# A change to a kernel

A Trainium2 kernel in raw Bass. Each change is traced through the code before it is run; then its result is given, and at the end why.

## The inputs

From the reference program:

~~~python
kernel_name = 'mk_vit_tower_d1_tok_img1024_r4_5d6909'
~~~

The reference program's inputs, by name, type and shape:

~~~text
x: float32 [16, 3, 96, 96]
L0_tok_W: float32 [768, 256]
L0_tok_b: float32 [256]
L0_tok_class_token: float32 [1, 1, 256]
L0_tok_pos_emb: float32 [1, 37, 256]
L0_attn_w_qkv: float32 [256, 768]
L0_attn_w_o: float32 [256, 256]
L0_ffn_w_queries: float32 [256, 256]
L0_ffn_keys: float32 [4, 128, 2, 32]
L0_ffn_down_embed: float32 [4096, 256]
L0_ffn_up_embed: float32 [4096, 256]
L0_ffn_w_gate: float32 [512, 256]
L0_ffn_w_up: float32 [512, 256]
L0_ffn_w_down: float32 [256, 512]
~~~

## The kernel

This version passes the check below. Parts that the changes do not touch are left out, as marked.

~~~python
import concourse.bass as bass
from concourse import mybir
from contextlib import ExitStack
F32 = mybir.dt.float32
F16 = mybir.dt.float16
F32R = mybir.dt.float32r
BF16 = mybir.dt.bfloat16
U32 = mybir.dt.uint32
ALU = mybir.AluOpType
ACT = mybir.ActivationFunctionType
AX = mybir.AxisListType
B, CIN, IMG, PATCH = 16, 3, 96, 16
SIDE = IMG // PATCH
D = 256
S = SIDE * SIDE + 1
T = B * S
KC_TOK = CIN * PATCH * PATCH // 128
DC = D // 128
H, DK = 16, 16
HP = 128 // DK
PER = 111 // S
GROUPS = [(b, min(PER, B - b)) for b in range(0, B, PER)]
ROWS = PER * S
FULL = B // PER
LEFT = B - FULL * PER
PAIRS = H // 2
FH, NK, FN, TOPK = 4, 128, 32, 8
SLOTS = FH * TOPK
E = 4096
EX = E // NK
INTER = 512
IC = INTER // 128
Q = 4
TT = 32
TILES = -(-T // 128)
TP = TILES * 128
BANK = 512
HALF = T // 2
ACT_HEADS = (1, 3, 5)
POOL_HEADS = (0, 2, 4)
SEGS = [4, 4, 6, 6, 12]
ROUND = 8
RING = 4
EPS = 1e-5
WSCALE = float(2 ** 14)
NEG = -1e30
C_ID = 0
C_COS = C_ID + 128
C_SIN = C_COS + S
C_CAUSAL = C_SIN + S
C_HEAD = C_CAUSAL + S
C_PAR = C_HEAD + HP
C_IOTA = C_PAR + 2 * DK
C_ALL = C_IOTA + 128
def valid(j):
    return min(TT, (T - j * 128) // Q)
def vit_tower(nc, x, w_tok, b_tok, cls_tok, pos, w_qkv, w_o, w_queries, keys, down_e, up_e,
              w_gate, w_up, w_down, consts, out):
    ctx = ExitStack()
    with ctx:
        def sb(name, shape, dt=F32):
            return ctx.enter_context(nc.sbuf_tensor(name, shape, dt))
        def sem(name):
            return ctx.enter_context(nc.semaphore(name))
        con = sb("con", [128, C_ALL])
        ident = con[:, C_ID:C_ID + 128]
        ident_h = sb("ident_h", [128, 128], BF16)
        ident_r = sb("ident_r", [128, 128], F32R)
        causal_h = sb("causal_h", [128, S], BF16)
        slot_a_words = RING * 2 * Q * EX * ROUND // 2
        w_words = DC * D + 2 * FH * NK + 2 * DC * INTER + 2 * TP
        late = sb("late", [128, max(slot_a_words, w_words)])
        A = late[:, 0:slot_a_words].bitcast(F16).rearrange("p (i a q x t) -> p i a q x t", i=RING, a=2, q=Q, x=EX)
        w_at = [0]
        def late_part(*dims):
            width = dims[0] * dims[1]
            w_at[0] += width
            return late[:, w_at[0] - width:w_at[0]].rearrange("p (a b) -> p a b", a=dims[0])
        wqT = late_part(DC, D)
        keysBD = late_part(2, FH * NK).rearrange("p a (h k) -> p a h k", h=FH)
        gateT = late_part(DC, INTER)
        upT = late_part(DC, INTER)
        qT = late_part(2, TP)
        downT = sb("downT", [128, IC, D])
        ue = sb("ue", [128, EX, D])
        rows = sb("rows", [128, TILES * D])
        hnT = rows[:, 0:DC * T].rearrange("p (k t) -> p k t", k=DC)
        resid = rows[:, :].rearrange("p (j d) -> p j d", j=TILES)
        actT = sb("actT", [128, IC, T])
        de = sb("de", [128, 2, 2, D])
        de_hi = sb("de_hi", [128, 2, 2, D], F32R)
        de_lo = sb("de_lo", [128, 2, 2, D], F32R)
        deT = sb("deT", [128, 3, 2, DC, 128], F32R)
        hn_hi = sb("hn_hi", [128, DC, T], F32R)
        hn_lo = sb("hn_lo", [128, DC, T], F32R)
        big = sb("big", [128, EX * T])
        sil = big[:, :].rearrange("p (e t) -> p e t", e=EX)
        at = 0
        def part(width):
            nonlocal at
            at += width
            assert at <= EX * T
            return big[:, at - width:at]
        tok_words = CIN * PATCH * IMG + KC_TOK * (T + D)
        early = part(tok_words)
        x_sb = early[:, 0:CIN * PATCH * IMG].rearrange("p (c r w) -> p c r w", c=CIN, r=PATCH)
        patchT = early[:, CIN * PATCH * IMG:tok_words - KC_TOK * D].rearrange("p (k t) -> p k t", k=KC_TOK)
        wtok = early[:, tok_words - KC_TOK * D:tok_words].rearrange("p (k n) -> p k n", k=KC_TOK)
        kexp = early[:, 0:2 * B * HP * S].rearrange("p (a b h s) -> p a b h s", a=2, b=B, h=HP)
        slot_words = max(14 * D, RING * ROUND * 128 // 2)
        slots = sb("slots", [128, slot_words])
        slots_h = slots[:, :].bitcast(F16)
        R = slots_h[:, 0:RING * ROUND * 128].rearrange("p (i y t) -> p i y t", i=RING, y=128)
        nat = slots[:, 0:14 * D].rearrange("p (a n) -> p a n", n=D)
        wq_nat, gate_nat, up_nat = nat[:, 0:2, :], nat[:, 2:6, :], nat[:, 6:10, :]
        down_nat = slots[:, 10 * D:14 * D].rearrange("p (a n) -> p a n", a=2)
        vT = slots[:, DC * T:3 * DC * T].rearrange("p (k b two s) -> p k b two s", k=DC, b=B, two=2)
        ue_flat = ue[:, :, :].rearrange("p e n -> p (e n)")
        qpad = ue_flat[:, 0:2 * PER * (FULL * ROWS + S)].rearrange("p (a x) -> p a x", a=2)
        vblk = ue_flat[:, 2 * PER * (FULL * ROWS + S):2 * PER * (FULL * ROWS + S) + B * D].rearrange("p (b c) -> p b c", b=B)
        x_re = ue_flat[:, 2 * PER * (FULL * ROWS + S):2 * PER * (FULL * ROWS + S) + CIN * PATCH * IMG].rearrange(
            "p (c w n) -> p c w n", c=CIN, w=SIDE)
        xnT = actT[:, :, :].rearrange("p c t -> p (c t)")[:, 0:DC * T].rearrange("p (k t) -> p k t", k=DC)
        wqkv = part(DC * 3 * D).rearrange("p (k n) -> p k n", k=DC)
        q_left = part(2 * LEFT * S).rearrange("p (a s) -> p a s", a=2)
        wo = part(DC * D).rearrange("p (k n) -> p k n", k=DC)
        posful = part(D)
        addend = part(D)
        h = part(len(GROUPS) * D).rearrange("p (g n) -> p g n", n=D)
        keys_nat = part(FH * 2 * FN).rearrange("p (a h n) -> p a h n", h=FH, a=2)
        pr = part(2 * H * S).rearrange("p (g h s) -> p g h s", g=2, h=H)
        pT = part(2 * PAIRS * ROWS).rearrange("p (g c r) -> p g c r", g=2, c=PAIRS)
        rot_at = at - 2 * H * S - 2 * PAIRS * ROWS
        rot = big[:, rot_at:rot_at + 4 * T].rearrange("p (i t) -> p i t", i=4)
        oT = part(2 * 2 * ROWS).rearrange("p (g a r) -> p g a r", g=2, a=2)
        xn = sb("xn", [128, 2, D])
        stats = sb("stats", [128, 6])
        mv = sb("mv", [128, 2])
        rs = sb("rs", [128, 1])
        veps, nhalf = sb("veps", [128, 1]), sb("nhalf", [128, 1])
        red = sb("red", [128, 3, H])
        top = sb("top", [128, 2, FH, TOPK])
        topi = sb("topi", [128, 2, FH, TOPK], U32)
        topf = sb("topf", [128, 2, FH, TOPK])
        cand = sb("cand", [128, FH, TOPK, TOPK])
        best = sb("best", [128, FH, TOPK])
        besti = sb("besti", [128, FH, TOPK], U32)
        sel = sb("sel", [128, 2, FH, TOPK], U32)
        self_ = sb("self_", [128, 2, FH, TOPK])
        pick = sb("pick", [128, 2, FH, TOPK])
        oneh = sb("oneh", [128, FH, TOPK, TOPK])
        iota_rep = sb("iota_rep", [128, 128, ROUND], F16)
        over = sb("over", [128, FH, TOPK])
        ex = sb("ex", [128, TILES, FH, TOPK])
        den = sb("den", [128, TILES, FH])
        pack = sb("pack", [128, TILES, 4, SLOTS], F16)
        packT = sb("packT", [128, TILES, 4, TT], F16)
        eqx = sb("eqx", [128, 2, EX, ROUND], F16)
        fin = xn
        sg = slots[:, 0:T]
        kT = slots[:, 0:DC * T].rearrange("p (a t) -> p a t", a=DC)
        ps = ctx.enter_context(nc.psum_tensor("ps", [128, 8, 512], F32))
        def flat(bank, width):
            return ps[:, bank:bank + 2, :].rearrange("p a c -> p (a c)")[:, 0:width]
        def halves(tile):
            return tile.rearrange("p (a t) -> p a t", a=2)
        h_dram = nc.dram_tensor("h_scratch", (T, D), F32, kind="Internal").ap()
        ld_con, ld_wtok, ld_pos, ld_bias = sem("ld_con"), sem("ld_wtok"), sem("ld_pos"), sem("ld_bias")
        ld_x = [sem(f"ld_x{c}") for c in range(CIN)]
        ld_qkv, ld_wo, ld_nat, ld_ue = sem("ld_qkv"), sem("ld_wo"), sem("ld_nat"), sem("ld_ue")
        ld_de = [sem("ld_de0"), sem("ld_de1")]
        ld_res, st_h = sem("ld_res"), sem("st_h")
        st_out = [sem("st_out0"), sem("st_out1")]
        var_ready, rstd_ready = sem("var_ready"), sem("rstd_ready")
        dve_chain, act_chain, pool_chain = sem("dve_chain"), sem("act_chain"), sem("pool_chain")
        s_const, s_zero = sem("s_const"), sem("s_zero")
        ld_gated, pe_gated, act_gated = sem("ld_gated"), sem("pe_gated"), sem("act_gated")
        pe_nat, act_nat, re_dve, re_act = sem("pe_nat"), sem("act_nat"), sem("re_dve"), sem("re_act")
        pe_patch, patch_dve, patch_act = sem("pe_patch"), sem("patch_dve"), sem("patch_act")
        pe_emb, xn_ready, pe_xn, xnT_ready = sem("pe_emb"), sem("xn_ready"), sem("pe_xn"), sem("xnT_ready")
        kexp_pool, q_ready, pe_qk, rope_done, kT_ready, kexp_dve, kexp_act = (
            sem("kexp_pool"), sem("q_ready"), sem("pe_qk"), sem("rope_done"), sem("kT_ready"), sem("kexp_dve"), sem("kexp_act"))
        pe_vT, vT_ready, pe_v, v_dve, v_act = sem("pe_vT"), sem("vT_ready"), sem("pe_v"), sem("v_dve"), sem("v_act")
        pe_sc, sc_sub, exp_done, prob_ready = sem("pe_sc"), sem("sc_sub"), sem("exp_done"), sem("prob_ready")
        pe_pT, pT_ready, pe_o, oT_ready, pe_wo = (
            sem("pe_pT"), sem("pT_ready"), sem("pe_o"), sem("oT_ready"), sem("pe_wo"))
        hn_ready, pe_hn, hnT_ready, hn_lo_ready, h_ready = (
            sem("hn_ready"), sem("pe_hn"), sem("hnT_ready"), sem("hn_lo_ready"), sem("h_ready"))
# ... lines 189 to 191 left out
        split_ready = sem("split_ready")
        pe_deT, deT_ready, pe_s, sil_ready = sem("pe_deT"), sem("deT_ready"), sem("pe_s"), sem("sil_ready")
        lg_ready, lg_exp, slots_ready = sem("lg_ready"), sem("lg_exp"), sem("slots_ready")
        eqx_ready, a_pool = sem("eqx_ready"), sem("a_pool")
        pe_p, g_ready, pe_out, fin_ready = sem("pe_p"), sem("g_ready"), sem("pe_out"), sem("fin_ready")
        rounds = [(j, t0, min(ROUND, valid(j) - t0)) for j in range(TILES) for t0 in range(0, valid(j), ROUND)]
        POOL_Q = 2
        NG = len(GROUPS)
        def weigh(engine, i, q):
            j, t0, w = rounds[i]
            own = slice(SLOTS * q, SLOTS * (q + 1))
            return engine.tensor_tensor(
                A[own, i % RING, :, q, :, 0:w],
                eqx[own, i % 2, :, 0:w].unsqueeze(1).broadcast_to([SLOTS, 2, EX, w]),
                packT[own, j, 2:4, t0:t0 + w].unsqueeze(2).broadcast_to([SLOTS, 2, EX, w]), ALU.mult)
        NG_BANKS = 6
        def load_experts(queue, e2):
            queue.dma_start(de[:, e2 % 2, :, :],
                            down_e[e2 * 256:(e2 + 1) * 256, :].rearrange("(a p) n -> p a n", p=128)
                            ).then_inc(ld_de[e2 % 2], 16)
        def load_pixels(queue, c):
            queue.dma_start(x_sb[0:SIDE * B, c].rearrange("p a w -> p (a w)"),
                            x[:, c, :, :].rearrange("b (r a) w -> r b (a w)", r=SIDE)).then_inc(ld_x[c], 16)
        block = ctx.enter_context(nc.Block())
        @block.sync
        def _(sp):
# ... lines 218 to 249 left out
            sp.wait_ge(st_h, 16 * NG)
            sp.wait_ge(pe_s, EX)
            for j in range(TILES):
                r = Q * valid(j)
                sp.dma_start(resid[0:r, j, :], h_dram[j * 128:j * 128 + r, :]).then_inc(ld_res, 16)
            for j in range(TILES):
                r = Q * valid(j)
                sp.wait_ge(fin_ready, j + 1)
                sp.dma_start(out[j * 128:j * 128 + r, :], fin[0:r, j % 2, :]).then_inc(st_out[j % 2], 16)
            for i in range(2):
                sp.wait_ge(st_out[i], 16 * len(range(i, TILES, 2)))
        @block.gpsimd
        def _(pool):
# ... lines 263 to 265 left out
            nc.gpsimd.memset(keysBD[:, :, :, :], 0.0).then_inc(s_zero, 1)
            nc.gpsimd.memset(qT[:, :, (TILES - 1) * 128:TP], 0.0).then_inc(s_zero, 1)
            def rstd(i, gi):
                r = GROUPS[gi][1] * S
                pool.wait_ge(var_ready, i + 1)
                nc.gpsimd.tensor_scalar(veps[0:r, :], mv[0:r, 1:2], EPS, None, ALU.add).then_inc(pool_chain, 1)
                pool.wait_ge(pool_chain, i + 2)
                nc.gpsimd.tensor_tensor(rs[0:r, :], veps[0:r, :], nhalf[0:r, :], ALU.pow).then_inc(rstd_ready, 1)
# ... lines 274 to 281 left out
            for i in range(EX // 2):
# ... lines 283 to 285 left out
                if i >= EX // 2 - 2:
                    pool.wait_ge(pe_sim, 2 * TILES)
                    pool.wait_ge(pe_gu, IC)
                    w = slot_a_words // 2
# ... lines 290 to 303 left out
        def _(act):
# ... lines 305 to 307 left out
            act.wait_ge(ld_con, 16)
            nc.scalar.copy(ident_h[:, :], ident).then_inc(s_const, 1)
            nc.scalar.copy(ident_r[:, :], ident).then_inc(s_const, 1)
            nc.scalar.copy(causal_h[:, :], con[:, C_CAUSAL:C_CAUSAL + S]).then_inc(s_const, 1)
            act.wait_ge(ld_x[CIN - 1], 16)
            for w in range(SIDE):
                nc.scalar.copy(x_re[0:SIDE * B, CIN - 1, w, :].rearrange("p (r n) -> p r n", r=PATCH),
                               x_sb[0:SIDE * B, CIN - 1, :, w * PATCH:(w + 1) * PATCH]).then_inc(re_act, 1)
            act.wait_ge(s_zero, 1)
            for u in range(1, 2 * KC_TOK, 2):
# ... lines 318 to 320 left out
                dst = dst.rearrange("p b (r c) -> p c r b", c=SIDE)[:, 3 * half:3 * half + 3]
                nc.scalar.copy(dst, ps[:, u % 4, 0:3 * SIDE * B].rearrange("p (c r b) -> p c r b", c=3, b=B)
                               ).then_inc(patch_act, 1)
            nc.scalar.copy(iota_rep[:, :, :], con[:, C_IOTA:C_IOTA + 128].unsqueeze(2).broadcast_to([128, 128, ROUND])
                           ).then_inc(s_const, 1)
            def xn_copy(gi):
                b0, n = GROUPS[gi]
                act.wait_ge(pe_xn, gi + 1)
                r = n * S
                nc.scalar.copy(xnT[:, :, b0 * S:b0 * S + r],
                               ps[:, 6 + gi % 2, 0:2 * r].rearrange("p (k t) -> p k t", k=2)).then_inc(xnT_ready, 1)
            for gi in range(NG - 2):
                xn_copy(gi)
            act.wait_ge(pe_nat, 1)
            nc.scalar.copy(wqT[:, :, :].rearrange("p k (a b) -> p (k a) b", a=2),
                           ps[:, 4, :].rearrange("p (a b) -> p a b", a=4)).then_inc(act_nat, 1)
            xn_copy(NG - 2)
            act.wait_ge(pe_nat, 2)
            act.wait_ge(s_zero, 3)
            for hh in range(FH):
                nc.scalar.copy(keysBD[32 * hh:32 * hh + 32, :, hh, :],
                               ps[32 * hh:32 * hh + 32, 5, 0:256].rearrange("p (a b) -> p a b", a=2)
                               ).then_inc(act_nat, 1)
            xn_copy(NG - 1)
            def gated_copy(u):
                act.wait_ge(pe_gated, u + 1)
                src = ps[:, u % 2, :].rearrange("p (a b) -> p a b", a=4)
                if u < 4:
                    dst = (gateT, upT)[u // 2][:, u % 2, :].rearrange("p (a b) -> p a b", a=4)
                else:
                    dst = downT[:, 2 * (u - 4):2 * (u - 4) + 2, :].rearrange("p k (a b) -> p (k a) b", a=2)
                nc.scalar.copy(dst, src).then_inc(act_gated, 1)
            def spread(a):
                act.wait_ge(kT_ready, 2 * (a + 1))
                for hh in ACT_HEADS:
                    nc.scalar.mul(kexp[:, a, :, hh, :], kT[:, a, :].rearrange("p (b s) -> p b s", s=S),
                                  con[:, C_HEAD + hh:C_HEAD + hh + 1]).then_inc(kexp_act, 1)
            spread(0)
            for c in range(DC):
                act.wait_ge(pe_vT, c + 1)
                src = ps[:, 2 * c:2 * c + 2, 0:HALF].rearrange("p a (b s) -> p a b s", s=S)
                for i in range(2):
                    nc.scalar.copy(vT[:, c, :, i, :].rearrange("p (a b) s -> p a b s", a=2), src
                                   ).then_inc(vT_ready, 1)
            spread(1)
            def values(u):
                act.wait_ge(pe_v, u + 1)
                for e in range(2):
                    nc.scalar.mul(
                        vblk[0:2 * S, 2 * u:2 * u + 2, :].rearrange("p b (c e d) -> p (b c) e d", e=2, d=DK)[:, :, e],
                        ps[0:2 * S, 2 + u % 6, :].rearrange("p (c e d) -> p c e d", e=2, d=DK)[:, :, e],
                        con[0:2 * S, C_PAR + e * DK:C_PAR + e * DK + 1]).then_inc(v_act, 1)
            def exponentials(gi):
                r = GROUPS[gi][1] * S
                act.wait_ge(sc_sub, gi + 1)
                nc.scalar.activation(pr[0:r, gi % 2], pr[0:r, gi % 2], ACT.Exp,
                                     scale=DK ** -0.5).then_inc(exp_done, 1)
            def hn_copy(gi):
                b0, n = GROUPS[gi]
                r = n * S
                act.wait_ge(pe_hn, gi + 1)
                for dst in (hnT, hn_hi):
                    nc.scalar.copy(dst[:, :, b0 * S:b0 * S + r],
                                   ps[:, 7, 0:2 * r].rearrange("p (k t) -> p k t", k=2)).then_inc(hnT_ready, 1)
            values(1)
            values(3)
            exponentials(0)
            values(5)
            values(7)
            exponentials(1)
            for gi, (b0, n) in enumerate(GROUPS):
                r = n * S
                act.wait_ge(pe_pT, gi + 1)
                if gi >= 2:
                    act.wait_ge(pe_o, gi - 1)
                nc.scalar.copy(pT[0:2 * S, gi % 2, :, 0:r].rearrange("p (a c) r -> p a c r", a=2),
                               ps[0:2 * S, 2:4, 0:4 * r].rearrange("p a (c r) -> p a c r", c=4)
                               ).then_inc(pT_ready, 1)
                if gi >= NG - 2:
                    gated_copy(3 * (gi - NG + 2))
                act.wait_ge(pe_o, gi + 1)
                if gi >= 2:
                    act.wait_ge(pe_wo, gi - 1)
                nc.scalar.copy(oT[:, gi % 2, :, 0:r],
                               ps[:, 4, 0:256].rearrange("p (a r) -> p a r", a=2)[:, :, 0:r]).then_inc(oT_ready, 1)
                if gi >= NG - 2:
                    gated_copy(3 * (gi - NG + 2) + 1)
                if gi >= 1:
                    hn_copy(gi - 1)
                if gi >= NG - 2:
                    gated_copy(3 * (gi - NG + 2) + 2)
                if gi + 2 < NG:
                    exponentials(gi + 2)
            def deT_copy(e):
                act.wait_ge(pe_deT, e + 1)
                if e >= 3:
                    act.wait_ge(pe_s, e - 2)
                nc.scalar.copy(deT[:, e % 3], ps[:, e % 2, :].bitcast(F32R)
                               .rearrange("p (i k y) -> p i k y", i=2, k=DC)).then_inc(deT_ready, 1)
            deT_copy(0)
            deT_copy(1)
            hn_copy(NG - 1)
            act.wait_ge(s_zero, 4)
            for p in range(2):
                act.wait_ge(pe_q, p + 1)
                nc.scalar.copy(qT[:, p, 0:BANK], ps[:, 2 + 2 * p, :]).then_inc(qT_ready, 1)
                nc.scalar.copy(qT[:, p, BANK:TP].rearrange("p (q t) -> p q t", q=Q)[:, :, 0:valid(TILES - 1)],
                               ps[:, 3 + 2 * p, 0:T - BANK].rearrange("p (q t) -> p q t", q=Q)).then_inc(qT_ready, 1)
            e = 0
            act.wait_ge(st_h, 16 * NG)
            for j, seg in enumerate(SEGS):
                for i in range(seg):
                    if j == TILES - 1 and i == 5:
                        act.wait_ge(lg_ready, TILES)
                        nc.scalar.activation(ex[:, :, :, :], ex[:, :, :, :], ACT.Exp).then_inc(lg_exp, 1)
                    if e + 2 < EX:
                        deT_copy(e + 2)
                    act.wait_ge(pe_s, e + 1)
                    nc.scalar.activation(halves(sil[:, e, :]), ps[:, 2 + 2 * (e % 2):4 + 2 * (e % 2), 0:HALF], ACT.Silu).then_inc(sil_ready, 1)
                    e += 1
                if j < IC:
                    act.wait_ge(pe_gate, j + 1)
                    if j >= 1:
                        act.wait_ge(gu_done, j)
                    nc.scalar.activation(halves(sg), ps[:, 2:4, 0:HALF], ACT.Silu).then_inc(gate_act, 1)
        @block.vector
        def _(dve):
            counts, newest = {}, []
            def chain(ins, then=dve_chain):
                counts[then] = counts.get(then, 0) + 1
                ins.then_inc(then, 1)
                newest[:] = [(then, counts[then])]
            def behind():
                dve.wait_ge(*newest[0])
            norms = [0]
            def norm(rows, src, dst, then):
                norms[0] += 1
                behind()
                chain(nc.vector.bn_stats(stats[0:rows, :], src))
                behind()
                chain(nc.vector.bn_aggr(mv[0:rows, :], stats[0:rows, :]), var_ready)
                dve.wait_ge(rstd_ready, norms[0])
                behind()
                chain(nc.vector.tensor_scalar(dst, src, mv[0:rows, 0:1], rs[0:rows, :],
                                              ALU.subtract, ALU.mult), then)
            for c in range(CIN - 1):
                dve.wait_ge(ld_x[c], 16)
                for w in range(SIDE):
                    chain(nc.vector.tensor_copy(x_re[0:SIDE * B, c, w, :].rearrange("p (r n) -> p r n", r=PATCH),
                                                x_sb[0:SIDE * B, c, :, w * PATCH:(w + 1) * PATCH]), re_dve)
            dve.wait_ge(s_zero, 1)
            for u in range(0, 2 * KC_TOK, 2):
                dve.wait_ge(pe_patch, u + 1)
                kc = u // 2
                dst = patchT[:, kc, :].rearrange("p (b s) -> p b s", s=S)[:, :, 1:]
                dst = dst.rearrange("p b (r c) -> p c r b", c=SIDE)[:, 0:3]
                chain(nc.vector.tensor_copy(dst, ps[:, u % 4, 0:3 * SIDE * B]
                                            .rearrange("p (c r b) -> p c r b", c=3, b=B)), patch_dve)
            dve.wait_ge(ld_pos, 16 * 2)
            chain(nc.vector.tensor_tensor(posful[0:ROWS, :], posful[0:ROWS, :], addend[0:ROWS, :], ALU.add))
            for gi, (b0, n) in enumerate(GROUPS):
                r = n * S
                dve.wait_ge(pe_emb, gi + 1)
                behind()
                chain(nc.vector.tensor_tensor(h[0:r, gi, :], ps[0:r, (4 + gi) % NG_BANKS, 0:D], posful[0:r, :], ALU.add))
                if gi >= 2:
                    dve.wait_ge(pe_xn, gi - 1)
                norm(r, h[0:r, gi, :], xn[0:r, gi % 2, :], xn_ready)
            cosb = con[:, C_COS:C_COS + S].unsqueeze(1).unsqueeze(1).broadcast_to([128, 2, B // 2, S])
            sinb = con[:, C_SIN:C_SIN + S].unsqueeze(1).unsqueeze(1).broadcast_to([128, 2, B // 2, S])
            def rotate(t):
                dve.wait_ge(pe_qk, t + 1)
                for i, (odd, table) in enumerate(((0, cosb), (1, sinb), (0, sinb), (1, cosb))):
                    src = ps[:, 4 * t + odd:4 * t + 4:2, 0:HALF].rearrange("p a (b s) -> p a b s", s=S)
                    behind()
                    chain(nc.vector.tensor_tensor(rot[:, i, :].rearrange("p (a b s) -> p a b s", a=2, s=S),
                                                  src, table, ALU.mult), rope_done if i == 3 else dve_chain)
                behind()
            def pieces(a):
                heads = slice(64 * a, 64 * a + 64)
                return ((heads, slice(0, 64), 0, ALU.subtract), (heads, slice(64, 128), 2, ALU.add))
            rotate(0)
            for a in range(2):
                for src, dst, i, op in pieces(a):
                    chain(nc.vector.tensor_tensor(kT[dst, a, :], rot[src, i, :], rot[src, i + 1, :], op), kT_ready)
            rotate(1)
            dve.wait_ge(s_zero, 2)
            for a in range(2):
                window = qpad[:, a, :].rearrange("p (i x) -> p i x", i=PER)[:, :, 0:FULL * ROWS]
                window = window.rearrange("p i (g r) -> p i g r", g=FULL)[:, :, :, 0:S]
                for src, dst, i, op in pieces(a):
                    v = [rot[src, i + n, 0:FULL * ROWS].rearrange("p (g i s) -> p i g s", i=PER, s=S)
                         for n in range(2)]
                    chain(nc.vector.tensor_tensor(window[dst], v[0], v[1], op), q_ready)
                    chain(nc.vector.tensor_tensor(q_left[dst, a, :], rot[src, i, FULL * ROWS:T],
                                                  rot[src, i + 1, FULL * ROWS:T], op), q_ready)
            behind()
            for a in range(2):
                for hh in range(HP):
                    if hh in ACT_HEADS + POOL_HEADS:
                        continue
                    chain(nc.vector.tensor_scalar(kexp[:, a, :, hh, :], kT[:, a, :].rearrange("p (b s) -> p b s", s=S),
                                                  con[:, C_HEAD + hh:C_HEAD + hh + 1], None, ALU.mult), kexp_dve)
            par = con[0:2 * S, C_PAR:C_PAR + 2 * DK].unsqueeze(1).broadcast_to([2 * S, 2 * PAIRS, 2 * DK])
            def values(u):
                dve.wait_ge(pe_v, u + 1)
                chain(nc.vector.tensor_tensor(
                    vblk[0:2 * S, 2 * u:2 * u + 2, :].rearrange("p b (c d) -> p (b c) d", d=2 * DK),
                    ps[0:2 * S, 2 + u % 6, :].rearrange("p (c d) -> p c d", d=2 * DK), par, ALU.mult), v_dve)
            def softmax_front(gi):
                r = GROUPS[gi][1] * S
                dve.wait_ge(pe_sc, gi + 1)
                if gi >= 2:
                    dve.wait_ge(pe_pT, gi - 1)
                sc = ps[0:r, 0:2, 0:HALF].rearrange("p a (h s) -> p a h s", s=S)
                behind()
                chain(nc.vector.tensor_reduce(red[0:r, 0, :].rearrange("p (a h) -> p a h", a=2), sc, AX.X, ALU.max))
                behind()
                chain(nc.vector.tensor_tensor(pr[0:r, gi % 2].rearrange("p (a h) s -> p a h s", a=2), sc,
                                              red[0:r, 0, :].rearrange("p (a h) -> p a h", a=2).unsqueeze(3)
                                              .broadcast_to([r, 2, HP, S]), ALU.subtract), sc_sub)
            def softmax_back(gi):
                r = GROUPS[gi][1] * S
                dve.wait_ge(exp_done, gi + 1)
                behind()
                chain(nc.vector.tensor_reduce(red[0:r, 1, :], pr[0:r, gi % 2], AX.X, ALU.add))
                behind()
                chain(nc.vector.reciprocal(red[0:r, 2, :], red[0:r, 1, :]))
                behind()
                chain(nc.vector.tensor_tensor(pr[0:r, gi % 2], pr[0:r, gi % 2],
                                              red[0:r, 2, :].unsqueeze(2).broadcast_to([r, H, S]), ALU.mult),
                      prob_ready)
            def hidden(gi):
                r = GROUPS[gi][1] * S
                dve.wait_ge(pe_wo, gi + 1)
                behind()
                chain(nc.vector.tensor_tensor(h[0:r, gi, :], ps[0:r, 5 + gi % 2, 0:D], h[0:r, gi, :], ALU.add), h_ready)
                if gi >= 2:
                    dve.wait_ge(pe_hn, gi - 1)
                norm(r, h[0:r, gi, :], xn[0:r, gi % 2, :], hn_ready)
# ... lines 561 to 579 left out
            def build_slots(i):
# ... lines 581 to 596 left out
                for q in range(Q if i < RING else Q - POOL_Q):
                    chain(weigh(nc.vector, i, q), slots_ready)
            for j in range(TILES):
                for p in range(2):
                    dve.wait_ge(pe_sim, 2 * j + p + 1)
# ... lines 602 to 647 left out
                if j < IC:
                    dve.wait_ge(gate_act, j + 1)
                    dve.wait_ge(pe_gu, j + 1)
                    chain(nc.vector.scalar_tensor_tensor(halves(actT[:, j, :]), halves(sg), WSCALE,
                                                         ps[:, 4:6, 0:HALF], ALU.mult, ALU.mult), gu_done)
            dve.wait_ge(lg_exp, 1)
            exf = ex[:, :, :, :].rearrange("p j h k -> p (j h) k")
# ... lines 655 to 659 left out
            chain(nc.vector.scalar_tensor_tensor(exf, exf, WSCALE,
                                                 denf.unsqueeze(2).broadcast_to([128, TILES * FH, TOPK]),
                                                 ALU.mult, ALU.mult))
            behind()
# ... lines 664 to 674 left out
            def finish(j):
                v = valid(j)
                dve.wait_ge(pe_out, j + 1)
                if j == 0:
                    dve.wait_ge(ld_res, 16 * TILES)
                if j >= 2:
                    dve.wait_ge(st_out[j % 2], 16 * (j // 2))
                chain(nc.vector.scalar_tensor_tensor(fin[0:Q * v, j % 2, :], ps[0:Q * v, 4 + j % 2, 0:D],
                                                     1.0 / WSCALE, resid[0:Q * v, j, :], ALU.mult, ALU.add),
                      fin_ready)
            for i, (j, t0, w) in enumerate(rounds):
# ... lines 686 to 694 left out
                elif RING <= i < len(rounds) - RING:
                    build_slots(i + RING)
                if t0 + w == valid(j) and j >= 1:
                    finish(j - 1)
            finish(TILES - 1)
        @block.tensor
        def _(pe):
            mm, tr = nc.tensor.matmul, nc.tensor.transpose
            pe.wait_ge(ld_con, 16)
            for u in range(2 * KC_TOK):
                kc, half = divmod(u, 2)
                c, px = kc // 2, slice(128 * (kc % 2), 128 * (kc % 2) + 128)
                if kc % 2 == 0 and half == 0:
                    if c < CIN - 1:
                        pe.wait_ge(re_dve, SIDE * (c + 1))
# ... lines 710 to 720 left out
            def rows_T(gi, ready, bank, done):
                r = GROUPS[gi][1] * S
                pe.wait_ge(ready, gi + 1)
                for k in range(DC):
                    last = tr(ps[:, bank, k * r:(k + 1) * r], xn[0:r, gi % 2, k * 128:(k + 1) * 128],
                              ident[0:r, 0:r])
                last.then_inc(done, 1)
            for gi, (b0, n) in enumerate(GROUPS):
                r = n * S
                for k in range(KC_TOK):
                    last = mm(ps[0:r, (4 + gi) % NG_BANKS, 0:D], patchT[:, k, b0 * S:b0 * S + r], wtok[:, k, :],
                              start=(k == 0), stop=(k == KC_TOK - 1))
                last.then_inc(pe_emb, 1)
# ... lines 734 to 746 left out
            def rope_input(t, a, odd):
                base = (D, 0)[t]
                for k in range(DC):
                    last = mm(ps[:, 4 * t + 2 * a + odd, 0:HALF], wqkv[:, k, base + odd:base + D:2],
                              xnT[:, k, a * HALF:(a + 1) * HALF], start=(k == 0), stop=(k == DC - 1))
                return last
            pe.wait_ge(ld_qkv, 16)
# ... lines 754 to 767 left out
            for c in range(DC):
                for a in range(2):
                    for k in range(DC):
                        last = mm(ps[:, 2 * c + a, 0:HALF], wqkv[:, k, 2 * D + c * 128:2 * D + (c + 1) * 128],
                                  xnT[:, k, a * HALF:(a + 1) * HALF], start=(k == 0), stop=(k == DC - 1))
                last.then_inc(pe_vT, 1)
            def values(u):
                for i in range(2):
                    b = 2 * u + i
                    for c in range(DC):
                        last = tr(ps[0:2 * S, 2 + u % 6, i * D + c * 128:i * D + (c + 1) * 128],
                                  vT[:, c, b, :, :].rearrange("p two s -> p (two s)"), ident)
                last.then_inc(pe_v, 1)
            def scores(gi, a):
                b0, n = GROUPS[gi]
                r = n * S
                if gi >= 1 and a == 0:
                    pe.wait_ge(sc_sub, gi)
                bank = a
                mm(ps[0:r, bank, 0:HALF], ident_h[0:r, 0:r],
                   causal_h[0:r, :].unsqueeze(1).broadcast_to([r, HP, S]), start=True, stop=False)
                for i in range(n):
                    w0 = (i * FULL + gi) * ROWS
                    last = mm(ps[0:r, bank, 0:HALF], qpad[:, a, w0:w0 + r] if gi < FULL else q_left[:, a, :],
                              kexp[:, a, b0 + i].rearrange("p h s -> p (h s)"), start=False, stop=(i == n - 1))
                if a == 1:
                    last.then_inc(pe_sc, 1)
            def probs_T(gi):
                r = GROUPS[gi][1] * S
                pe.wait_ge(prob_ready, gi + 1)
                if gi >= 1:
                    pe.wait_ge(pT_ready, gi)
                for c in range(PAIRS):
                    last = tr(ps[0:2 * S, 2 + c // 4, (c % 4) * r:(c % 4 + 1) * r],
                              pr[0:r, gi % 2, 2 * c:2 * c + 2, :].rearrange("p h s -> p (h s)"), ident[0:r, 0:r])
                last.then_inc(pe_pT, 1)
            def attend(gi):
# ... lines 805 to 808 left out
                for i in range(n):
                    for c in range(PAIRS):
                        p0 = 32 * (c % 4)
                        col = 128 * (c // 4) + i * S
                        last = mm(ps[p0:p0 + 32, 4, col:col + S],
                                  vblk[0:2 * S, b0 + i, 32 * c:32 * c + 32],
                                  pT[0:2 * S, gi % 2, c, i * S:(i + 1) * S], start=True, stop=True,
                                  tile_position=(0, p0))
                last.then_inc(pe_o, 1)
            def project(gi):
                r = GROUPS[gi][1] * S
                pe.wait_ge(oT_ready, gi + 1)
                if gi >= 2:
                    pe.wait_ge(h_ready, gi - 1)
                for k in range(DC):
                    last = mm(ps[0:r, 5 + gi % 2, 0:D], oT[:, gi % 2, k, 0:r], wo[:, k, :], start=(k == 0),
                              stop=(k == DC - 1))
                last.then_inc(pe_wo, 1)
# ... lines 827 to 833 left out
            pe.wait_ge(kexp_act, 2 * len(ACT_HEADS))
            pe.wait_ge(s_const, 4)
            scores(0, 0)
            scores(0, 1)
            pe.wait_ge(v_dve, 1)
            values(6)
            pe.wait_ge(v_act, 2)
            values(7)
            scores(1, 0)
            scores(1, 1)
            pe.wait_ge(v_dve, B // 4)
            pe.wait_ge(v_act, B // 2)
            pe.wait_ge(ld_wo, 16)
            def gated_T(u):
                if u == 0:
                    pe.wait_ge(ld_gated, 16 * 3)
                    pe.wait_ge(sc_sub, NG)
                if u >= 2:
                    pe.wait_ge(act_gated, u - 1)
                if u < 4:
                    k = u % 2
                    blocks = [(gate_nat, up_nat)[u // 2][:, a, k * 128:(k + 1) * 128] for a in range(4)]
                else:
                    blocks = [down_nat[:, a, k * 128:(k + 1) * 128] for k in (2 * u - 8, 2 * u - 7) for a in range(2)]
                for i, src in enumerate(blocks):
                    last = tr(ps[:, u % 2, i * 128:(i + 1) * 128], src, ident)
                last.then_inc(pe_gated, 1)
            for gi in range(NG):
                spare = 3 * (gi - NG + 2)
                probs_T(gi)
                if gi + 2 < NG:
                    scores(gi + 2, 0)
                else:
                    gated_T(spare)
                attend(gi)
                if gi + 2 < NG:
                    scores(gi + 2, 1)
                else:
                    gated_T(spare + 1)
                project(gi)
                if gi >= 1:
                    if gi >= 2:
                        pe.wait_ge(hnT_ready, 2 * (gi - 1))
                    rows_T(gi - 1, hn_ready, 7, pe_hn)
                if gi + 2 >= NG:
                    gated_T(spare + 2)
            def de_T(e):
                i = (e // 2) % 2
                if e % 2 == 0:
                    pe.wait_ge(split_ready, 2 * (e // 2 + 1))
                if e >= 2:
                    pe.wait_ge(deT_ready, e - 1)
                for n, src in enumerate((de_hi, de_lo)):
                    for k in range(DC):
                        last = tr(ps[:, e % 2, (2 * n + k) * 128:(2 * n + k + 1) * 128].bitcast(F32R),
                                  src[:, i, e % 2, k * 128:(k + 1) * 128], ident_r[:, :])
                last.then_inc(pe_deT, 1)
            pe.wait_ge(act_gated, 6)
            de_T(0)
            de_T(1)
            pe.wait_ge(hnT_ready, 2 * (NG - 1))
            rows_T(NG - 1, hn_ready, 7, pe_hn)
            pe.wait_ge(hnT_ready, 2 * NG)
            for p in range(2):
                for a in range(2):
                    for k in range(DC):
                        cols = (slice(0, BANK), slice(BANK, T))[a]
                        last = mm(ps[:, 2 + 2 * p + a, 0:cols.stop - cols.start], wqT[:, k, p * 128:(p + 1) * 128],
                                  hnT[:, k, cols],
                                  start=(k == 0), stop=(k == DC - 1))
                last.then_inc(pe_q, 1)
            def sims(j, p):
                if j >= 1:
                    pe.wait_ge(sim_read, 2 * (j - 1) + p + 1)
                mm(ps[:, 6 + p, :], qT[:, p, j * 128:(j + 1) * 128],
                   keysBD[:, p, :, :].rearrange("p h k -> p (h k)"), start=True, stop=True).then_inc(pe_sim, 1)
            pe.wait_ge(qT_ready, 4)
            def gated(bank, w, c, done):
                for a in range(2):
                    for k in range(DC):
                        last = mm(ps[:, bank + a, 0:HALF], w[:, k, c * 128:(c + 1) * 128],
                                  hnT[:, k, a * HALF:(a + 1) * HALF], start=(k == 0), stop=(k == DC - 1))
                last.then_inc(done, 1)
            pe.wait_ge(hn_lo_ready, 2)
            e = 0
            for j, seg in enumerate(SEGS):
                for _ in range(seg):
                    if e + 2 < EX:
                        de_T(e + 2)
                    pe.wait_ge(deT_ready, e + 1)
                    if e >= 2:
                        pe.wait_ge(sil_ready, e - 1)
                    for a in range(2):
                        parts = [(i, src, k) for k in range(DC) for i, src in ((0, hn_hi), (0, hn_lo), (1, hn_hi))]
                        for n, (i, src, k) in enumerate(parts):
                            last = mm(ps[:, 2 + 2 * (e % 2) + a, 0:HALF], deT[:, e % 3, i, k, :],
                                      src[:, k, a * HALF:(a + 1) * HALF], start=(n == 0), stop=(n == len(parts) - 1))
                    last.then_inc(pe_s, 1)
                    if e == 0:
                        sims(0, 0)
                        sims(0, 1)
                    e += 1
                if j < IC:
                    pe.wait_ge(sil_ready, e - 1)
                    gated(2, gateT, j, pe_gate)
                    pe.wait_ge(sil_ready, e)
                    gated(4, upT, j, pe_gu)
                if j + 1 < TILES:
                    sims(j + 1, 0)
                    sims(j + 1, 1)
                if j < IC:
                    pe.wait_ge(gate_act, j + 1)
                    pe.wait_ge(gu_done, j + 1)
            n_p = 0
            def experts(j, lo, hi, n_g):
                v = valid(j)
                acc = ps[0:Q * v, 4 + j % 2, 0:D]
                if lo == 0:
                    if j == 0:
                        pe.wait_ge(sil_ready, EX)
                        pe.wait_ge(ld_ue, 16 * 4)
                    if j >= 2:
                        pe.wait_ge(fin_ready, j - 1)
                    for c in range(IC):
                        mm(acc, actT[:, c, j * 128:j * 128 + Q * v], downT[:, c, :], start=(c == 0), stop=False)
                    pe.wait_ge(g_ready, n_g)
                for e in range(lo, hi):
                    last = mm(acc, sil[:, e, j * 128:j * 128 + Q * v], ue[:, e, :], start=False, stop=(e == EX - 1))
                if hi == EX:
                    last.then_inc(pe_out, 1)
            for j in range(TILES):
                n_g, done = n_p, 0
                n_r = -(-valid(j) // ROUND)
                for i in range(n_r):
                    if j >= 1:
                        hi = EX * (i + 1) // n_r
                        experts(j - 1, done, hi, n_g)
                        done = hi
                    w = min(ROUND, valid(j) - i * ROUND)
                    pe.wait_ge(slots_ready, Q * (n_p + 1) if n_p < RING
                               else Q * RING + (Q - POOL_Q) * (n_p - RING + 1))
                    if n_p >= RING:
                        pe.wait_ge(a_pool, POOL_Q * (n_p - RING + 1))
                    if n_p == 1:
                        pe.wait_ge(sil_ready, EX - 1)
                    if n_p >= 2:
                        pe.wait_ge(g_ready, n_p - 1)
                    for t in range(w):
                        dense = flat(2 * (n_p % 2), 2 * BANK)[:, Q * EX * t:Q * EX * (t + 1)]
                        for a in range(2):
                            last = mm(dense, R[:, n_p % RING, :, t],
                                      A[:, n_p % RING, a, :, :, t].rearrange("p q x -> p (q x)"),
                                      start=(a == 0), stop=(a == 1))
                    last.then_inc(pe_p, 1)
                    n_p += 1
            experts(TILES - 1, 0, EX, n_p)
def constants():
    import numpy as np
    c = np.zeros((128, C_ALL), np.float32)
    c[:, C_ID:C_ID + 128] = np.eye(128)
    half = DK // 2
    freq = (1.0 / np.float32(10000.0) ** (np.arange(half, dtype=np.float32) / half)).astype(np.float32)
    ang = (np.arange(S, dtype=np.float32)[None, :] * freq[:, None]).astype(np.float32)
    pair = np.arange(128) % half
    c[:, C_COS:C_COS + S] = np.cos(ang)[pair]
    c[:, C_SIN:C_SIN + S] = np.sin(ang)[pair]
    row = np.arange(128) % S
    c[:, C_CAUSAL:C_CAUSAL + S] = np.where(np.arange(S)[None, :] <= row[:, None], 0.0, NEG)
    c[:, C_HEAD:C_HEAD + HP] = np.arange(HP)[None, :] == (np.arange(128) % 64 // half)[:, None]
    c[:, C_PAR:C_PAR + 2 * DK] = (np.arange(2 * DK) // DK)[None, :] == (np.arange(128) // S)[:, None]
    c[:, C_IOTA:C_IOTA + 128] = np.arange(128)[None, :]
    return c
_INS = ["x", "L0_tok_W", "L0_tok_b", "L0_tok_class_token", "L0_tok_pos_emb", "L0_attn_w_qkv", "L0_attn_w_o",
        "L0_ffn_w_queries", "L0_ffn_keys", "L0_ffn_down_embed", "L0_ffn_up_embed", "L0_ffn_w_gate",
        "L0_ffn_w_up", "L0_ffn_w_down"]
def kernel(**inputs):
    import numpy as _np
    import concourse.bacc as _bacc
    from concourse.bass_utils import run_bass_kernel_spmd as _run
    nc = _bacc.Bacc("TRN2", target_bir_lowering=False, num_devices=1)
    arrays, args = {}, []
    for name in _INS:
        a = _np.ascontiguousarray(inputs[name])
        arrays[f"in_{name}"] = a
        args.append(nc.dram_tensor(f"in_{name}", a.shape, mybir.dt.from_np(a.dtype), kind="ExternalInput").ap())
    c = constants()
    arrays["in_consts"] = c
    args.append(nc.dram_tensor("in_consts", c.shape, F32, kind="ExternalInput").ap())
    out = nc.dram_tensor("out_0", (T, D), F32, kind="ExternalOutput").ap()
    vit_tower(nc, *args, out)
    r = _run(nc, [arrays], core_ids=[0])
    return r.results[0]["out_0"].reshape(B, S, D)
~~~

## The check

Each version is built for the chip and then run in the instruction-level simulator with its race detector on. The run must end, and the outputs must be finite and agree with the reference within bounds. A version can fail by a data race, a semaphore race, a deadlock, NaN or inf, wrong values, a read of memory that it has not written, or a refusal by the build. The simulator fills memory that was never written with NaN and refuses most reads of bytes that still belong to an earlier tile. The race detector takes semaphore waits and drains, with what follows from them, as order. Queue order serves between TensorE's matmuls and transposes, except in the row-tile case below; on another engine it does not order a compute instruction's write after an earlier compute instruction's read, whatever the distance. It also counts as data races, when nothing orders them, two engines on one PSUM bank and 32-partition quadrant, reads included; two matmuls from different row tiles of one tiling mode into one bank and quadrant; and two Pool instructions in which different Q7 cores both read or both write the same 16 partitions, the cores being counted from each operand's start partition. A wait on an engine's compute instruction covers its earlier compute instructions. Most reads of SBUF or PSUM bytes last written under another tensor's name are refused, padding included.

## Change 1, to the kernel above

~~~diff
--- before.py
+++ after.py
@@ -38,7 +38,7 @@
 HALF = T // 2
 ACT_HEADS = (1, 3, 5)
 POOL_HEADS = (0, 2, 4)
-SEGS = [4, 4, 6, 6, 12]
+SEGS = [3, 4, 5, 5, 15]
 ROUND = 8
 RING = 4
 EPS = 1e-5
@@ -430,7 +430,7 @@
             act.wait_ge(st_h, 16 * NG)
             for j, seg in enumerate(SEGS):
                 for i in range(seg):
-                    if j == TILES - 1 and i == 5:
+                    if j == TILES - 1 and i == 7:
                         act.wait_ge(lg_ready, TILES)
                         nc.scalar.activation(ex[:, :, :, :], ex[:, :, :, :], ACT.Exp).then_inc(lg_exp, 1)
                     if e + 2 < EX:
~~~

### Trace

1. The diff, hunk by hunk.
 - `SEGS = [3, 4, 5, 5, 15]` replaces `[4, 4, 6, 6, 12]`. It sets how many experts run before each gate/up slice, in the Activation and TensorE loops. PSUM banks 2 to 5, `sil`, `deT`, `sil_ready`, `pe_s`, `pe_gate`, `pe_gu`, `gate_act` and `gu_done` are touched through it.
 - `i == 7` replaces `i == 5`: the place in the last segment where Activation waits on `lg_ready` and runs the Exp over `ex`.

2. Counts. E = 4096 and NK = 128 give EX = 32. T = 16·37 = 592, so TILES = 5 and IC = 4. The new sum is 3+4+5+5+15 = 32, so every expert is still run, and five segments match TILES. Running totals e at the segment ends were 4, 8, 14, 20, 32; they are now 3, 7, 12, 17, 32. Nothing is skipped.

3. The Exp wait. Can `act.wait_ge(lg_ready, TILES)` at e = 17+7 = 24 (formerly 20+5 = 25) hold up its own producer? Vector's last tile starts from `dve.wait_ge(pe_sim, ...)` up to 10. TensorE issues `sims(4, 0)` and `sims(4, 1)` after segment 3, at e = 17. Vector's tile 3 needs `gate_act` 4, issued by Activation after segment 3, and `pe_gu` 4, issued just before those sims. All of these precede e = 24 on their queues. The lines that raise `lg_ready` are left out; the printed waits show no cycle. The Exp is still issued once, since 7 < 15.

4. Pool's clearing of A. For i >= 14 it waits `pe_sim` 10 and `pe_gu` 4, both reached around e = 17. `de_T(28)` is issued at e = 26 and needs `split_ready` 30. The sims come before that, so this wait can still be met. The order of Pool's split and memset is left out, but either order leaves this satisfiable.

5. PSUM banks at a segment end. Expert e is written to `ps[:, 2 + 2 * (e % 2) + a, 0:HALF]`: even experts use banks 2 and 3, odd ones 4 and 5. Activation reads the same pair in the Silu that increments `sil_ready`. After the segment TensorE runs `pe.wait_ge(sil_ready, e - 1)`, then `gated(2, gateT, j, pe_gate)` on banks 2 and 3, then `pe.wait_ge(sil_ready, e)`, then `gated(4, upT, j, pe_gu)` on banks 4 and 5. Does the weaker first wait still cover banks 2 and 3?
 - Old totals were all even. At e = 4 the last expert was 3 (banks 4, 5), and `sil_ready` >= 3 meant experts 0 to 2 had been read, expert 2 in banks 2 and 3 included.
 - New j = 0: e = 3. The last expert is 2, in banks 2 and 3. The wait is `sil_ready` >= 2, which covers experts 0 and 1 only.

6. Is there another order between expert 2's Silu and `gated(2, ...)` at j = 0? TensorE's waits during expert 2 are: `de_T(4)`, with `split_ready` 6 and `deT_ready` 3; `deT_ready` 3; `sil_ready` 1. `deT_ready` 3 is raised by `deT_copy(2)`, issued on Activation before Silu 0. None follows Silu 2. Activation's `act.wait_ge(pe_s, 3)` lets that Silu start when expert 2's matmuls end, which is exactly when TensorE may go on to the gate matmuls. The first of them has `start=(k == 0)` and overwrites the 296 columns that the Silu reads. `act.wait_ge(pe_gate, 1)` comes after the Silu and orders nothing backwards for TensorE. The Trainium skill's PSUM page says that a TensorE write and a ScalarE read on one bank and quadrant at once is a collision that the hardware does not arbitrate; here the data can also be replaced before it is read.

7. The other ends. j = 1: e = 7, last expert 6 in banks 2 and 3, wait 6, so the same hole. j = 2: e = 12, last expert 11 in banks 4 and 5, wait 11 covers expert 10: sound. j = 3: e = 17, last expert 16 in banks 2 and 3, wait 16 covers experts 0 to 15 only: the hole again. On resuming, expert 3 writes banks 4 and 5 after `gu_done` 1, so Vector's read of them is covered.

8. Weighing. The moved Exp and the totals hold up, and no cycle of waits appears. The odd segment ends leave the gate matmuls on banks 2 and 3 unordered against Activation's Silu of the last expert, first at j = 0, on every schedule, since no wait joins them. Wrong values in `sil` may follow, but the unordered pair is met first. The forecast is a data race on PSUM banks 2 and 3.

Verdict before the run: it fails with a data race (chance of passing: 3 in 100).

### Result

The version failed with a data race.

~~~text
PsumBankConflict: PSUM bank conflict (core 0): Activation READ(ps) and the earlier PE WRITE(ps) both use PSUM bank 2, partitions 0-31, and nothing orders them: the earlier instruction is PE instruction #481 and engine Activation is only synchronized with PE instructions through #480.
Prior Instruction I-2069 :  PE Matmult wait:S[sil_ready]>=2 out=[dt.float32@ps_set+1024:[[4096, 128], [1, 296]]] in=[dt.float32@rows_set:[[1280, 128], [1, 296]], dt.float32@late_set+1536:[[4864, 128], [1, 128]]] start_tensor_calc=True stop_tensor_calc=False tile_size=(128, 128) tile_position=(0, 0) 
Current Instruction I-500 : ACT Activation wait:S[pe_s]>=3 out=[dt.float32@big_set+1184:[[18944, 128], [1, 592]]] in=[dt.float32@ps_set+1024:[[4096, 128], [512, 2], [1, 296]], 0, 1, 0] func=ActivationFunctionType.Silu  update:S[sil_ready]++1
~~~

## Trying a fix

Steps 5 and 6 found it: Activation I-500, waiting `pe_s` >= 3, is expert 2's Silu on bank 2; PE I-2069, waiting `sil_ready` >= 2, is the first matmul of `gated(2, gateT, 0, pe_gate)`. Step 7's ends at 7 and 17 share the line.

~~~diff
--- before.py
+++ after.py
@@ -935,5 +935,5 @@
                     e += 1
                 if j < IC:
-                    pe.wait_ge(sil_ready, e - 1)
+                    pe.wait_ge(sil_ready, e - 1 + e % 2)
                     gated(2, gateT, j, pe_gate)
                     pe.wait_ge(sil_ready, e)
~~~

The wait becomes 3, 7, 11 and 17, so it covers the last expert in banks 2 and 3 at every segment end; the following wait on e still guards banks 4 and 5. Those Silus precede Activation's wait on `pe_gate` and need only `pe_s` already raised, so no cycle arises. No count or space changes. The remaining risk is a left-out line tied to the old segment lengths or a fault hidden behind this one; a pass is likely. Chance of passing: 90 in 100.

The patched version passed the check.

The run confirms that waits of 3, 7, 11 and 17 order the gate matmuls behind every Silu of banks 2 and 3, and the check met no second fault behind the first; the patched version was not run on a chip. The patch cures the fault. `SEGS` and the moved Exp stay. Given up at the three odd ends is the overlap of the gate matmuls with the last expert's Silu, which was the race itself.

## Why change 1 failed

The rule that decides comes from the check: two engines on one PSUM bank and quadrant, a read against a write included, need an order from waits. The old even totals supplied it, since the last expert was then always in banks 4 and 5.

A run on a chip could go wrong too: the gate matmul may overwrite expert 2's sums before they are read, and the PSUM page reports errors and wrong data for such overlaps.

The trace in hindsight. Steps 5 and 6 decided it: the count against the bank parity, then the search for any other order, which found none. Recounted, the totals 3, 7, 12, 17, 32 and the holes at j = 0, 1 and 3 hold; j = 2 is sound, since a wait of 11 covers expert 10. The failing run stopped at the first hole, so it showed nothing of the later ones. Steps 3 and 4 rested partly on left-out lines, the source of `lg_ready` and Pool's split, and said so. The patched version keeps the new segments and the moved Exp and ran to the end, so those waits are met.

To carry over. When a loop is cut at new points and buffers alternate by index parity, recount at each cut which buffer the last item used, and whether a wait of count minus one still covers the buffer reused next.
